# A change to a kernel

A Trainium2 kernel in raw Bass. Each change is traced through the code before it is run; then its result is given, and at the end why.

## The inputs

From the reference program:

~~~python
kernel_name = 'mk_xattn_ffn_d1_seqx_r8_4ef74f'
~~~

The reference program's inputs, by name, type and shape:

~~~text
x: float32 [32, 128, 128]
ctx_1024: float32 [32, 128, 128]
mask_BxS2_bf1: bool [32, 128]
L0_xattn_Wq: float32 [128, 128]
L0_xattn_Wkv: float32 [256, 128]
L0_xattn_Wc: float32 [128, 128]
L0_ffn_router_w: float32 [8, 128]
L0_ffn_w1: float32 [8, 512, 128]
L0_ffn_b1: float32 [8, 512]
L0_ffn_w2: float32 [8, 128, 512]
L0_ffn_b2: float32 [8, 128]
~~~

## The kernel

This version passes the check below. Parts that the changes do not touch are left out, as marked.

~~~python
import math
from contextlib import ExitStack
import concourse.bass as bass
from concourse import mybir
F32 = mybir.dt.float32
BF16 = mybir.dt.bfloat16
U8 = mybir.dt.uint8
I32 = mybir.dt.int32
U32 = mybir.dt.uint32
ALU = mybir.AluOpType
ACT = mybir.ActivationFunctionType
AX = mybir.AxisListType
P = 128
BATCH, SEQ, D = 32, 128, 128
HEADS = 16
HD = D // HEADS
PAIRS = HEADS // 2
GB = 4
GROUPS = BATCH // GB
GT = GB * SEQ
EPS = 1e-5
EXPERTS, FF = 8, 512
FC = FF // P
HALF = P // 2
SLOT = 2 * HD
# ... lines 26 to 28 left out
Q_PARTS = (0, 0, 1, 1, 0, 2)
K_PARTS = (0, 1, 0, 1, 2, 0)
SLOTS = 8
SIDE = 6
PART_DMAS = len(Q_PARTS)
UNITS = HEADS // 4
LAG = 3
LAST_SLOT = BATCH + LAG + 1
# ... lines 37 to 43 stand in the diff
TOPK = 2
REGION = TOKENS + P
ROW = D + 2
# ... lines 47 to 67 left out
RANKS_STEP = 14
ROUTE_STEPS = 20
PAD_CONSTS = 5
# ... lines 71 to 86 stand in the diff
        def sb(name, shape, dt=F32):
            return stack.enter_context(nc.sbuf_tensor(name, shape, dt))
        def ps(name, shape, dt=F32):
            return stack.enter_context(nc.psum_tensor(name, shape, dt))
        def sem(name):
            return stack.enter_context(nc.semaphore(name))
        xw = sb("xw", [P, BATCH, WIDE])
        xs = xw[:, :, 0:D]
        logits = xw[:, :, D:WIDE]
# ... lines 96 to 101 stand in the diff
        wq_c = sb("wq_c", [P, D])
        centre = sb("centre", [P, P])
        wkv_sb = sb("wkv_sb", [P, 2 * D])
# ... lines 105 to 108 left out
        ctx_sb = [sb(f"ctx{i}", [P, GT]) for i in range(RING)]
# ... lines 110 to 118 left out
        xq_t = sb("xq_t", [P, GT])
        qpart = [sb(f"qpart{i}", [P, GT], BF16) for i in range(3)]
        kpart = [sb(f"kpart{i}", [P, GT], BF16) for i in range(3)]
        krest, qrest = sb("krest", [P, GT]), sb("qrest", [P, GT])
        SW = PAIRS * GT // 2
        stacks = sb("stacks", [P, 2 * RING * SW])
        kstack = [stacks[:, (2 * i) * SW:(2 * i + 1) * SW].bitcast(BF16).rearrange("p (i t) -> p i t", i=PAIRS)
                  for i in range(RING)]
        qstack = [stacks[:, (2 * i + 1) * SW:(2 * i + 2) * SW].bitcast(BF16).rearrange("p (i t) -> p i t", i=PAIRS)
                  for i in range(RING)]
        shift = [sb(f"shift{i}", [P, 2 * 4 * PAIRS]) for i in range(2)]
        shift4 = [t[:].rearrange("p (h r i) -> p h r i", h=2, r=4) for t in shift]
        shift_high = [t[:].bitcast(BF16).rearrange("p (c two) -> p c two", two=2)[:, :, 1] for t in shift]
# ... lines 132 to 139 stand in the diff
        denom = sb("denom", [P, HEADS])
        attn_t = sb("attn_t", [P, 2, SEQ])
        y = sb("y", [P, HEADS, HD])
# ... lines 143 to 145 left out
        w2_sb = sb("w2_sb", [P, EXPERTS, FC, D])
# ... lines 147 to 154 left out
        before = sb("before", [P, P], BF16)
# ... lines 156 to 159 left out
        top = [[sb(f"top{k}_{i}", [P, GB]) for i in range(RR)] for k in range(TOPK)]
        index, gap, scaled_gap, ratio = ([sb(f"{name}{i}", [P, GB]) for i in range(RR)] for name in ("index", "gap", "scaled_gap", "ratio"))
        row_f = [sb(f"row_f{i}", [P, TOPK, GB]) for i in range(RR)]
        row_i = [sb(f"row_i{i}", [P, TOPK, GB], U32) for i in range(RR)]
# ... lines 164 to 170 left out
        def carve(region):
            at = [0]
# ... lines 173 to 184 left out
        expert_of, start_of = (lone(TILES).bitcast(I32) for _ in range(2))
        count, done, earlier, ceil_new = (lone(EXPERTS) for _ in range(4))
        floor_ceil = lone(2 * EXPERTS).rearrange("p (e k) -> p e k", k=2)
        ends = [lone(2 * EXPERTS) for _ in range(2)]
# ... lines 189 to 191 left out
        over = lone(2 * EXPERTS * (TOKENS // P)).rearrange("p (e k j) -> p e k j", e=EXPERTS, k=2)
        passed, passed2 = (lone(max(FIRST * EXPERTS, REST * 2 * EXPERTS)) for _ in range(2))
        expert_f, start_f = lone(FIRST), lone(FIRST)
        flat = [probs[i][:] for i in range(2)]
# ... lines 196 to 201 left out
        prep = ps("prep", [P, GT])
        tail = ps("tail", [P, GT])
        heads = ps("heads", [P, GT])
        feed = ps("feed", [P, GT])
        shift_ps = prep[:].bitcast(BF16)[0:2 * 4 * PAIRS, 6 * SEQ:7 * SEQ]
        heads_ps = heads[:, 0:2 * SEQ].rearrange("p (h c) -> p h c", c=VW)
        first_total_ps, total_ps = feed[:, GT - EXPERTS:GT], tail[:, GT - EXPERTS:GT]
        rank_ps = [(tail if r == ROUND - 1 else feed)[:, 0:GB * EXPERTS] for r in range(ROUND)]
        proj_ps = prep[:, PROJ:PROJ + WIDE]
# ... lines 211 to 223 stand in the diff
        router_loaded = sem("router_loaded")
        xt_turned = sem("xt_turned")
        xt_copied = sem("xt_copied")
# ... lines 227 to 230 left out
        mask_prep = sem("mask_prep")
        cleared = sem("cleared")
        terms_stored = sem("terms_stored")
        ctx_loaded = [sem(f"ctx_loaded{i}") for i in range(RING)]
        terms_loaded = sem("terms_loaded")
        k_loaded = sem("k_loaded")
        q_loaded = sem("q_loaded")
        shift_loaded = [sem(f"shift_loaded{i}") for i in range(2)]
        ident_zero = sem("ident_zero")
        ident_made = sem("ident_made")
        pow_set = sem("pow_set")
        iotas_made = sem("iotas_made")
# ... lines 243 to 249 stand in the diff
        values_zero = sem("values_zero")
        values_set = sem("values_set")
# ... lines 252 to 260 left out
        q_split = sem("q_split")
        k_done = sem("k_done")
        k_split = sem("k_split")
# ... lines 264 to 304 left out
        w2_loaded = sem("w2_loaded")
# ... lines 306 to 315 left out
        y_sent = [sem(f"y_sent{i}") for i in range(TRING)]
        found_loaded = [sem(f"found_loaded{i}") for i in range(GROUPS)]
# ... lines 318 to 327 stand in the diff
            eng.wait_ge(terms_loaded, 32 * (g + 1))
            eng.wait_ge(k_loaded, 16 * PART_DMAS * (g + 1))
# ... lines 330 to 332 left out
        def batches(r):
            return slice(GB * r, GB * (r + 1))
        def rows_gone(eng, r):
            eng.wait_ge(rows_sent[r % RR], 16 * TOPK * GB * (r // RR + 1))
        def feeding(s, lag):
            g, off = divmod(s + lag, GB)
            return g if off == 0 and 2 <= g < GROUPS else None
        def turning(s):
            g, off = divmod(s - XT_AT, GB)
            return g if off == 0 and 0 <= g < GROUPS else None
# ... lines 343 to 351 left out
        def table_values(engine, row, t, high):
            return nc.values_load_multi_w_load_instructions(row[0:1, t:min(t + BULK, FIRST if t < FIRST else TILES)], engines=(engine,),
                                                            min_val=0, max_val=high,
                                                            skip_runtime_bounds_check_because="counts of at most TOKENS rows bound it")[1]
        found_d = result_d.rearrange("(k p b) d -> k p b d", k=TOPK, b=BATCH)
# ... lines 357 to 365 stand in the diff
                if g >= RING:
                    sp.wait_ge(sexp_done, UNITS * GB * (g - RING + 1))
                if 0 < g < RING:
# ... lines 369 to 377 stand in the diff
                    tile, parts, src, landed = kstack[g % RING], K_PARTS, kpart[part], k_loaded
                else:
                    sp.wait_ge(q_split, 4 * g + (1, 3, 4)[part])
                    tile, parts, src, landed = qstack[g % RING], Q_PARTS, qpart[part], q_loaded
                for slot in range(len(parts)):
                    if parts[slot] == part:
                        sp.dma_start(tile[slot::SLOTS], src[:]).then_inc(landed, 16)
            def load_shift(n):
                sp.wait_ge(shift_copied, n + 1)
                rows = qstack[n // GB % RING][SIDE::2 * SLOTS]
                sp.dma_start(rows[:, :, n % GB * SEQ:(n % GB + 1) * SEQ], shift_t[n % 2][:]).then_inc(shift_loaded[n % 2], 16)
            load_x(0)
            sp.dma_start(mask_cols8[:], mask_t).then_inc(mask_cols_loaded, 16)
            sp.dma_start(mask_rows8[:], mask).then_inc(masks_loaded, 16)
# ... lines 392 to 416 stand in the diff
                g = feeding(s, 5)
                if g is not None:
                    load_terms(g)
                    load_part(g, 0, "k")
                g = feeding(s, 4)
                if g is not None:
                    load_part(g, 1, "k")
                    load_part(g, 2, "k")
                g = feeding(s, 3)
                if g is not None:
                    load_part(g, 0, "q")
                g = feeding(s, 2)
                if g is not None:
                    load_part(g, 1, "q")
# ... lines 431 to 444 stand in the diff
                    sp.dma_start(b2_sb[:], b2.to_broadcast([P, EXPERTS * D])).then_inc(bias_loaded, 16)
                if s == 17:
                    sp.wait_ge(consts_made, PAD_CONSTS)
                    sp.dma_start(dispatch_d[EXPERTS * REGION:, :], pad_row[:]).then_inc(idle_rows_stored, 16)
            def load_tile(t, r, at):
                if t >= TRING:
                    sp.wait_ge(y_sent[r], ring_count(t - TRING, r))
                sp.dma_start(xg[r], dispatch_d[bass.ds(at, P), :]).then_inc(xg_loaded[r], 16)
# ... lines 453 to 456 left out
            def store_pad(at):
                sp.dma_start(dispatch_d[bass.ds(at, P), :], pad_row[:]).then_inc(pads_sent, 16)
# ... lines 459 to 486 left out
            def store_out(g):
                part = slice(GB * g, GB * (g + 1))
                sp.wait_ge(found_added, 2 * (g + 1))
                sp.dma_start(out[:, part, :], xs[:, part, :]).then_inc(out_stored, 16)
# ... lines 491 to 494 left out
            for g in range(FIRST_GROUPS, GROUPS):
                part = slice(GB * g, GB * (g + 1))
                for k in range(TOPK):
                    sp.dma_start(found[k][:, part, :], found_d[k, :, part, :]).then_inc(found_loaded[g], 16)
            for g in range(FIRST_GROUPS - 1, GROUPS):
                store_out(g)
# ... lines 501 to 506 stand in the diff
            pool.wait_ge(ident_zero, 3)
            for m, fill in ((ident, 1.0), (centre, 1.0 - 1.0 / D), (ident_b, 1.0)):
                nc.gpsimd.affine_select(out=m[:], in_=m[:], compare_op=ALU.not_equal, fill=fill, base=0,
                                        pattern=[[-1, P]], channel_multiplier=1).then_inc(ident_made, 1)
# ... lines 511 to 521 stand in the diff
                nc.gpsimd.tensor_tensor(rstd[:, first:end], var_eps[:, first:end],
                                        minus_half[:].to_broadcast([P, end - first]), ALU.pow).then_inc(ln_rstd, 1)
                pool.wait_ge(ln_rstd, part + 1)
                pool.wait_ge(mask_prep, 1)
                nc.gpsimd.tensor_tensor(qscale[:, first:end], rstd[:, first:end], mask_cols[:, first:end],
                                        ALU.mult).then_inc(ln_scale, 1)
            def scale_rows(g):
# ... lines 529 to 531 left out
                part = slice(GB * g, GB * (g + 1))
                scale = qscale[:, part].rearrange("p (b o) -> p b o", o=1).to_broadcast([P, GB, D])
                nc.gpsimd.tensor_tensor(xq[:], xs[:, part, :], scale, ALU.mult).then_inc(xq_ready, 1)
            def split_low(g, rest, parts, split):
                pool.wait_ge(split, 4 * g + 3)
                nc.gpsimd.tensor_tensor(parts[2][:], rest[:], parts[1][:], ALU.subtract).then_inc(split, 1)
# ... lines 538 to 543 left out
                pool.wait_ge(shift_split, 2 * n + 1)
                nc.gpsimd.tensor_tensor(whole[:, :, 2, :], whole[:, :, 1, :], high[:, :, 1, :], ALU.subtract).then_inc(shift_split, 1)
            def prepare_values(i):
# ... lines 547 to 556 stand in the diff
            split_low(1, krest, kpart, k_split)
            query_scale(2)
            split_low(1, qrest, qpart, q_split)
            def constants():
                nc.gpsimd.iota(iota_i[:], [[1, EXPERTS]], base=EXPERTS, channel_multiplier=0).then_inc(iotas_made, 1)
                nc.gpsimd.iota(place_i[:], [[TOKENS, TOPK], [1, BATCH]], base=0, channel_multiplier=BATCH).then_inc(iotas_made, 1)
                nc.gpsimd.iota(first_row_i[:], [[REGION, EXPERTS]], base=0, channel_multiplier=0).then_inc(iotas_made, 1)
                nc.gpsimd.iota(tile_lim_i[:], [[P - 1, 2], [P, TOKENS // P]], base=0, channel_multiplier=0).then_inc(iotas_made, 1)
                nc.gpsimd.iota(tile_no_i[:], [[1, FIRST]], base=0, channel_multiplier=0).then_inc(iotas_made, 1)
# ... lines 566 to 568 left out
                nc.gpsimd.affine_select(out=before[:], in_=before[:], compare_op=ALU.is_gt, fill=0.0, base=0,
                                        pattern=[[1, P]], channel_multiplier=-1).then_inc(ranks_set, 1)
                pool.wait_ge(iotas_made, 5)
            def row_scale(r):
                at = batches(r)
                pool.wait_ge(ln2_var, r + 1)
                nc.gpsimd.tensor_tensor(rstd2[:, at], var_eps2[:, at],
                                        minus_half[:].to_broadcast([P, GB]), ALU.pow).then_inc(ln2_rstd, 1)
                pool.wait_ge(ln2_rstd, r + 1)
                pool.wait_ge(ln2_minus, r + 1)
                nc.gpsimd.tensor_tensor(offset[:, at], moments2[:, at, 0], rstd2[:, at], ALU.mult).then_inc(offset_made, 1)
# ... lines 580 to 588 left out
            def scale_gap(r):
                routed(pool, r, GAP_STEP)
                pool.wait_ge(ln2_rstd, r + 1)
                nc.gpsimd.tensor_tensor(scaled_gap[r % RR][:], gap[r % RR][:], rstd2[:, batches(r)], ALU.mult).then_inc(gap_scaled, 1)
            def share_ratio(r):
                pool.wait_ge(gap_scaled, r + 1)
                nc.gpsimd.tensor_tensor(ratio[r % RR][:], euler[:].to_broadcast([P, GB]), scaled_gap[r % RR][:], ALU.pow).then_inc(ratio_done, 1)
# ... lines 596 to 613 left out
                    send_ready(r)
                send_row(r, sent[r])
                sent[r] += 1
# ... lines 617 to 625 stand in the diff
                    constants()
                if s in (5, 8):
                    query_scale(3 if s == 5 else 4)
                g = feeding(s, 6)
                if g is not None:
                    scale_rows(g)
                g = feeding(s, 5)
                if g is not None:
                    split_low(g, krest, kpart, k_split)
                g = feeding(s, 3)
                if g is not None:
                    split_low(g, qrest, qpart, q_split)
# ... lines 638 to 649 left out
                for lag, count in SENDS.items():
# ... lines 651 to 673 left out
            def store_tile(t, r, first=False):
# ... lines 675 to 677 left out
                nc.gpsimd.tensor_tensor(wait_taker[:], zero[:], zero[:], ALU.add).then_inc(wait_taken, 1)
# ... lines 679 to 687 left out
        def _(act):
            act.dma_start(wkv_sb[:], wkv_t).then_inc(kv_loaded, 16)
            act.dma_start(ctx_sb[0][:], ctx_t[:, 0:GT]).then_inc(ctx_loaded[0], 16)
            act.dma_start(wq_sb[:], wq_t).then_inc(q_weights_loaded, 16)
            def split_k(g, bank):
# ... lines 693 to 695 left out
                nc.scalar.activation(kpart[0][:], bank[:], ACT.Copy).then_inc(k_split, 1)
            def split_k_rest(g):
                act.wait_ge(k_split, 4 * g + 2)
                nc.scalar.activation(kpart[1][:], krest[:], ACT.Copy).then_inc(k_split, 1)
# ... lines 700 to 704 left out
            def split_q(g, bank):
# ... lines 706 to 708 left out
                nc.scalar.activation(qpart[0][:], bank[:], ACT.Copy).then_inc(q_split, 1)
            def split_q_rest(g):
                act.wait_ge(q_split, 4 * g + 2)
                nc.scalar.activation(qpart[1][:], qrest[:], ACT.Copy).then_inc(q_split, 1)
            def copy_v(g):
# ... lines 714 to 717 left out
                nc.scalar.activation(values_at[g % 2][:, :, :, 0:HD],
                                     feed[:].rearrange("p (x h d) -> p x h d", h=2, d=HD), ACT.Copy).then_inc(v_copied, 1)
# ... lines 720 to 726 left out
            def copy_xt(g):
# ... lines 728 to 730 left out
                nc.scalar.activation(x_t[:], heads[:], ACT.Copy).then_inc(xt_copied, 1)
            def copy_attn(n):
# ... lines 733 to 735 left out
                nc.scalar.activation(attn_t[:].rearrange("p c q -> p (c q)"), tail[:, 0:2 * SEQ], ACT.Copy).then_inc(attn_copied, 1)
# ... lines 737 to 751 left out
            def norm_row(r, b):
# ... lines 753 to 757 left out
                nc.scalar.activation(rows_out[r % RR][:, b, 0, 0:D], xs[:, n, :], ACT.Identity, bias=offset[:, n:n + 1],
# ... lines 759 to 766 left out
            def load_part(side, part):
                if side == "k":
                    act.wait_ge(k_split, 3)
                    tile, parts, src, landed = kstack[0], K_PARTS, kpart[part], k_loaded
                else:
                    act.wait_ge(q_split, (1, 3, 4)[part])
                    tile, parts, src, landed = qstack[0], Q_PARTS, qpart[part], q_loaded
                for slot in range(len(parts)):
                    if parts[slot] == part:
                        act.dma_start(tile[slot::SLOTS], src[:]).then_inc(landed, 16)
            split_k(0, feed)
            act.wait_ge(wq_centred, 1)
            nc.scalar.activation(wq_c[:], heads[:, 0:D], ACT.Copy).then_inc(wq_copied, 1)
            split_k_rest(0)
            copy_xqt(0, prep)
            act.wait_ge(cleared, CLEARS[0])
            load_part("k", 1)
            split_q(0, prep)
            split_q_rest(0)
            load_part("q", 1)
            load_part("q", 2)
            split_k(1, tail)
            copy_xqt(1, heads)
            split_k_rest(1)
            split_q(1, heads)
# ... lines 792 to 799 stand in the diff
                if g is not None:
                    split_k(g, feed)
                g = feeding(s, 5)
                if g is not None:
                    copy_xqt(g, feed)
                g = feeding(s, 4)
# ... lines 806 to 812 left out
                if turning(s) is not None:
                    copy_xt(turning(s))
# ... lines 815 to 820 left out
                if s == 2:
                    act.wait_ge(router_centred, 1)
                    nc.scalar.activation(y_t[:], heads[:, 0:D], ACT.Copy).then_inc(router_set, 1)
                    nc.scalar.activation(ident_wide[:, D:WIDE], heads[:, D:WIDE], ACT.Copy).then_inc(router_set, 1)
                if s == 3:
                    act.wait_ge(router_through, 1)
                    nc.scalar.activation(wc_wide[:, D:WIDE], heads[:, 0:EXPERTS], ACT.Copy).then_inc(wide_set, 1)
# ... lines 828 to 880 left out
        def _(pe):
            def project_k(g, bank):
                ctx_ready(pe, g)
                nc.tensor.matmul(bank[:], wkv_sb[:, 0:D], ctx_sb[g % RING][:], start=True, stop=True).then_inc(k_done, 1)
# ... lines 885 to 889 left out
            def project_q(g, bank):
                pe.wait_ge(xqt_copied, g + 1)
                nc.tensor.matmul(bank[:], wq_c[:], xq_t[:], start=True, stop=True).then_inc(q_done, 1)
# ... lines 893 to 944 left out
            def turn_x(g, n):
                pe.wait_ge(y_ready, n)
                for b in range(GB):
                    last = nc.tensor.transpose(heads[:, b * SEQ:(b + 1) * SEQ], xs[:, GB * g + b, :], ident)
                last.then_inc(xt_turned, 1)
# ... lines 950 to 967 left out
            def rank(r):
# ... lines 969 to 975 left out
                nc.tensor.matmul(rank_ps[r], ones_b[:],
                                 carry[:, r, :].rearrange("p (o e) -> p o e", o=1).to_broadcast([P, GB, EXPERTS]),
                                 start=False, stop=True).then_inc(ranks_done, 1)
            def centre_router():
                pe.wait_ge(out_weights_loaded, 16)
                pe.wait_ge(q_split, 6)
                nc.tensor.transpose(heads[:, 0:D], wc_sb, ident)
                pe.wait_ge(router_loaded, 16)
                nc.tensor.matmul(heads[:, D:WIDE], centre[:], router_sb[:], start=True, stop=True).then_inc(router_centred, 1)
            def route_outputs():
                pe.wait_ge(router_set, 2)
                nc.tensor.matmul(heads[:, 0:EXPERTS], y_t[:], ident_wide[:, D:WIDE], start=True, stop=True).then_inc(router_through, 1)
            pe.wait_ge(kv_loaded, 16)
            project_k(0, feed)
            pe.wait_ge(ident_made, 3)
            pe.wait_ge(q_weights_loaded, 16)
            nc.tensor.matmul(heads[:, 0:D], centre[:], wq_sb[:], start=True, stop=True).then_inc(wq_centred, 1)
            turn_xq(0, prep)
            pe.wait_ge(wq_copied, 1)
# ... lines 995 to 1001 stand in the diff
                if m is not None and m % GB == 0:
                    stack_ready(pe, m // GB)
# ... lines 1004 to 1011 stand in the diff
                    project_k(g, feed)
                g = feeding(s, 5)
                if g is not None:
                    pe.wait_ge(k_split, 4 * g + 2)
                    turn_xq(g, feed)
                scores(m, e, 1)
                r = routing(s, 3)
                if r is not None:
                    if r == 0:
                        pe.wait_ge(ranks_set, 2)
                    pe.wait_ge(q_split, 4 * min(r + 4, GROUPS - 1) + 2)
                    if r == FIRST_ROUNDS:
                        pe.wait_ge(table_steps, 1)
# ... lines 1025 to 1030 stand in the diff
                    attend(a)
                if 0 < s <= BATCH:
                    if s == 1:
                        pe.wait_ge(q_split, 2)
# ... lines 1035 to 1038 left out
                g = feeding(s, 5)
                if g is not None:
                    project_q(g, feed)
                if s % GB == 1 and s // GB < GROUPS:
                    g = s // GB
                    pe.wait_ge(q_split, 4 * min(g + 1, GROUPS - 1) + 2)
                    if g == 0:
                        pe.wait_ge(k_split, 2)
# ... lines 1047 to 1058 left out
                if 0 <= a < BATCH:
                    if a == 0:
                        pe.wait_ge(wide_set, 1)
                    if turning(s) is not None:
                        pe.wait_ge(xt_copied, turning(s) + 1)
# ... lines 1064 to 1098 left out
            pe.wait_ge(w2_loaded, 16 * EXPERTS)
# ... lines 1100 to 1109 left out
                if t and bulk_at(t):
                    experts = table_values(mybir.EngineType.PE, expert_of, t, EXPERTS - 1)
                between(t)
# ... lines 1113 to 1122 stand in the diff
                for n in range(first, end):
                    nc.vector.bn_stats(stats[:, n, :], xs[:, n, :]).then_inc(ln_stats, 1)
            def row_moments(part):
                at = slice(*LN_PARTS[part])
                dve.wait_ge(ln_stats, at.stop)
                nc.vector.tensor_tensor(mean_diff[:, at], stats[:, at, 1], stats[:, at, 4], ALU.subtract).then_inc(ln_moments, 1)
                nc.vector.tensor_tensor(moment_sum[:, at], stats[:, at, 2], stats[:, at, 5], ALU.add).then_inc(ln_moments, 1)
                dve.wait_ge(ln_moments, 4 * part + 2)
                nc.vector.scalar_tensor_tensor(out=diff_sq[:, at], in0=mean_diff[:, at], scalar=0.25, in1=mean_diff[:, at],
                                               op0=ALU.mult, op1=ALU.mult).then_inc(ln_moments, 1)
                nc.vector.tensor_scalar(moment_sum[:, at], moment_sum[:, at], 1.0 / D, EPS,
                                        ALU.mult, ALU.add).then_inc(ln_moments, 1)
                dve.wait_ge(ln_moments, 4 * part + 4)
                nc.vector.tensor_tensor(var_eps[:, at], moment_sum[:, at], diff_sq[:, at], ALU.add).then_inc(ln_var, 1)
            def split_rest(g, bank, rest, parts, split):
                dve.wait_ge(split, 4 * g + 1)
                nc.vector.tensor_tensor(rest[:], bank[:], parts[0][:], ALU.subtract).then_inc(split, 1)
            def take_max(n, u):
# ... lines 1141 to 1146 left out
                nc.vector.tensor_reduce(shift4[n % 2][:, hp, 0, 4 * m:4 * m + 4], smax[hp][:], AX.X, ALU.max,
                                        negate=True).then_inc(max_taken, 1)
            def normalise(n):
                dve.wait_ge(heads_done, n + 1)
                nc.vector.reciprocal(denom[:], heads_ps[:, :, HD]).then_inc(denom_done, 1)
# ... lines 1152 to 1154 left out
                nc.vector.tensor_tensor(y[:], heads_ps[:, :, 0:HD],
                                        denom[:].rearrange("p (h o) -> p h o", o=1).to_broadcast([P, HEADS, HD]),
                                        ALU.mult).then_inc(y_ready, 1)
            def row_stats2(n):
                dve.wait_ge(resid_done, n + 1)
                nc.vector.bn_stats(stats2[:, n, :], xs[:, n, :]).then_inc(ln2_stats, 1)
# ... lines 1161 to 1163 left out
            def row_var2(r):
                at = batches(r)
                dve.wait_ge(ln2_moments, at.stop)
                nc.vector.tensor_scalar(moments2[:, at, 0], moments2[:, at, 0], -1.0, None, ALU.mult).then_inc(ln2_minus, 1)
                nc.vector.tensor_scalar(var_eps2[:, at], moments2[:, at, 1], EPS, None, ALU.add).then_inc(ln2_var, 1)
# ... lines 1169 to 1172 left out
            def top_of(r, k):
                i, src = r % RR, (logits[:, batches(r), :], masked[r % RR][:])[k]
# ... lines 1175 to 1178 left out
                nc.vector.tensor_reduce(top[k][i][:], src, AX.X, ALU.max).then_inc(route_steps[i], 1)
            def mark_equal(r, k):
                i, src = r % RR, (logits[:, batches(r), :], masked[r % RR][:])[k]
                routed(dve, r, (1, 7)[k])
                nc.vector.tensor_tensor(tmp8[i][:], src, wide(top[k], r), ALU.is_equal).then_inc(route_steps[i], 1)
            def mark_number(r, k):
                i = r % RR
                routed(dve, r, (2, 8)[k])
                nc.vector.scalar_tensor_tensor(out=tmp8[i][:], in0=tmp8[i][:], scalar=-float(EXPERTS), in1=ids(),
                                               op0=ALU.mult, op1=ALU.add).then_inc(route_steps[i], 1)
            def first_number(r, k):
                i = r % RR
                routed(dve, r, (3, 9)[k])
                nc.vector.tensor_reduce(index[i][:], tmp8[i][:], AX.X, ALU.min).then_inc(route_steps[i], 1)
            def choose(r, k):
                i = r % RR
                routed(dve, r, (4, 10)[k])
                nc.vector.scalar_tensor_tensor(out=chosen[i][:, k], in0=ids(), scalar=-float(EXPERTS), in1=wide(index, r),
                                               op0=ALU.add, op1=ALU.is_equal).then_inc(route_steps[i], 1)
            def mask_first(r):
                i = r % RR
                routed(dve, r, 5)
                nc.vector.scalar_tensor_tensor(out=masked[i][:], in0=chosen[i][:, 0], scalar=-3.0e38, in1=logits[:, batches(r), :],
                                               op0=ALU.mult, op1=ALU.add).then_inc(route_steps[i], 1)
            def pick(r):
                routed(dve, r, PICKED_STEP - 1)
                nc.vector.tensor_tensor(picked[:, batches(r), :], chosen[r % RR][:, 0], chosen[r % RR][:, 1],
                                        ALU.add).then_inc(route_steps[r % RR], 1)
            def top_gap(r):
                routed(dve, r, 7)
                nc.vector.tensor_tensor(gap[r % RR][:], top[1][r % RR][:], top[0][r % RR][:], ALU.subtract).then_inc(route_steps[r % RR], 1)
            def sum_round(r):
                routed(dve, r, PICKED_STEP)
                nc.vector.tensor_reduce(round_sum[:], picked[:, batches(r), :].rearrange("p b e -> p e b"), AX.X,
                                        ALU.add).then_inc(summed, 1)
            def carry_on(r):
# ... lines 1215 to 1217 left out
                nc.vector.tensor_tensor(carry[:, r + 1, :], carry[:, r, :], round_sum[:], ALU.add).then_inc(carried, 1)
            def row_ranks(r):
                i = r % RR
                dve.wait_ge(ranks_done, r + 1)
                nc.vector.tensor_tensor(tmp8[i][:], rank_ps[r].rearrange("p (b e) -> p b e", b=GB),
                                        first_row[:].rearrange("p (o e) -> p o e", o=1).to_broadcast([P, GB, EXPERTS]),
                                        ALU.add).then_inc(route_steps[i], 1)
            def row_terms(r):
# ... lines 1226 to 1229 left out
                nc.vector.tensor_tensor(both, both, ranks, ALU.mult).then_inc(route_steps[i], 1)
            def row_numbers(r):
                i = r % RR
                routed(dve, r, RANKS_STEP + 1)
                nc.vector.tensor_reduce(row_f[i][:].rearrange("p k b -> p (k b)"), chosen[i][:].rearrange("p k b e -> p (k b) e"), AX.X,
                                        ALU.add).then_inc(route_steps[i], 1)
# ... lines 1236 to 1239 left out
            def share_sum(r):
                i = r % RR
                dve.wait_ge(ratio_done, r + 1)
                nc.vector.tensor_scalar(index[i][:], ratio[i][:], 1.0, None, ALU.add).then_inc(route_steps[i], 1)
# ... lines 1244 to 1249 left out
            def share_second(r):
                i = r % RR
                routed(dve, r, ROUTE_STEPS - 1)
                nc.vector.tensor_tensor(rows_out[i][:, :, 1, D], rows_out[i][:, :, 0, D], ratio[i][:], ALU.mult).then_inc(route_steps[i], 1)
            steps = [0]
            def step(ins):
                steps[0] += 1
                ins.then_inc(mask_prep, 1)
            def first_rows():
                dve.wait_ge(ln_scale, 1)
                scale = qscale[:, 0:GB].rearrange("p (b o) -> p b o", o=1).to_broadcast([P, GB, D])
                nc.vector.tensor_tensor(xq[:], xs[:, 0:GB, :], scale, ALU.mult).then_inc(xq_ready, 1)
# ... lines 1262 to 1291 stand in the diff
                ins.then_inc(consts_made, 1)
                dve.wait_ge(consts_made, consts[0])
# ... lines 1294 to 1298 left out
            def spread(t, n):
                return t.rearrange("p (e o) -> p e o", o=1).to_broadcast([1, t.shape[1], n])
            def by_tile(t, n):
                return t.rearrange("p (o e) -> p o e", o=1).to_broadcast([1, n, t.shape[1]])
            def first(t):
                return t[:, 0:FIRST * EXPERTS].rearrange("p (t e) -> p t e", e=EXPERTS)
            def rest(t):
                return t[:, 0:REST * 2 * EXPERTS].rearrange("p (t e) -> p t e", e=2 * EXPERTS)
            def hop(n, by, width):
                a, b = ends[n % 2], ends[(n + 1) % 2]
                link(nc.vector.tensor_copy(b[:, 0:by], a[:, 0:by]))
                link(nc.vector.tensor_tensor(b[:, by:width], a[:, by:width], a[:, 0:width - by], ALU.add))
            def table_first(part):
                whole = floor_ceil[:, :, 1]
                if part == 0:
# ... lines 1314 to 1317 left out
                    link(nc.vector.tensor_reduce(floor_ceil, over, AX.X, ALU.add))
                    link(nc.vector.tensor_copy(ends[0][:, 0:EXPERTS], whole))
                    hop(0, 1, EXPERTS)
                if part == 1:
# ... lines 1322 to 1324 left out
                    link(nc.vector.tensor_scalar(earlier, earlier, -1.0, float(FIRST), ALU.mult, ALU.add))
                    link(nc.vector.scalar_tensor_tensor(out=done, in0=earlier, scalar=0.0, in1=whole, op0=ALU.max, op1=ALU.min))
                if part == 2:
                    link(nc.vector.tensor_scalar(steps_at[:, 0:EXPERTS], whole, -float(P), float(REGION), ALU.mult, ALU.add))
                    link(nc.vector.tensor_tensor(first(passed), spread(tile_no, EXPERTS), by_tile(ends[1][:, 0:EXPERTS], FIRST), ALU.is_ge))
                    link(nc.vector.tensor_reduce(expert_f, first(passed), AX.X, ALU.add))
                    link(nc.vector.tensor_copy(expert_of[:, 0:FIRST], expert_f))
                    link(nc.vector.tensor_tensor(first(passed2), first(passed), by_tile(steps_at[:, 0:EXPERTS], FIRST), ALU.mult))
                    link(nc.vector.tensor_reduce(start_f, first(passed2), AX.X, ALU.add))
                    link(nc.vector.scalar_tensor_tensor(out=start_of[:, 0:FIRST], in0=tile_no, scalar=float(P), in1=start_f,
                                                        op0=ALU.mult, op1=ALU.add))
# ... lines 1336 to 1350 stand in the diff
                if s == 7:
                    dve.wait_ge(iotas_made, 5)
# ... lines 1353 to 1357 left out
                    assert consts[0] == PAD_CONSTS
# ... lines 1359 to 1363 left out
                if r is not None:
                    mark_number(r, 1)
# ... lines 1366 to 1374 stand in the diff
                if r is not None:
                    top_of(r, 0)
# ... lines 1377 to 1393 left out
                g = feeding(s, 6)
                if g is not None:
                    split_rest(g, feed, krest, kpart, k_split)
# ... lines 1397 to 1420 left out
                if m < BATCH:
                    take_max(m, 3)
# ... lines 1423 to 1428 stand in the diff
                if r is not None:
                    first_number(r, 0)
                r = routing(s, 2)
# ... lines 1432 to 1490 left out
            def norm_rows(r):
                dve.wait_ge(offset_made, r + 1)
                rows_gone(dve, r - RR)
                for b in range(GB):
                    n = GB * r + b
                    nc.vector.tensor_scalar(rows_out[r % RR][:, b, 0, 0:D], xs[:, n, :], rstd2[:, n:n + 1], offset[:, n:n + 1],
                                            ALU.mult, ALU.add).then_inc(rows_normed, 1)
# ... lines 1498 to 1544 left out
            def add_found(g):
                part = slice(GB * g, GB * (g + 1))
                dve.wait_ge(found_loaded[g], 32)
                for k in range(TOPK):
                    nc.vector.tensor_tensor(xs[:, part, :], xs[:, part, :], found[k][:, part, :], ALU.add).then_inc(found_added, 1)
                    if not k:
                        dve.wait_ge(found_added, 2 * g + 1)
            def add_bias(t, i, e):
# ... lines 1553 to 1556 left out
                nc.vector.tensor_tensor(biased[i].rearrange("p (c t) -> p c t", c=FC),
                                        up_ps[i].rearrange("p (c t) -> p c t", c=FC), bias, ALU.add).then_inc(bias_added, 1)
            def sum_y(t, i, e):
# ... lines 1560 to 1562 left out
                nc.vector.tensor_tensor(y_sum[i], down_ps[i], b2_sb[:, bass.ds(e * D, D)], ALU.add).then_inc(y_summed, 1)
# ... lines 1564 to 1614 left out
~~~

## The check

Each version is built for the chip and then run in the instruction-level simulator with its race detector on. The run must end, and the outputs must be finite and agree with the reference within bounds. A version can fail by a data race, a semaphore race, a deadlock, NaN or inf, wrong values, a read of memory that it has not written, or a refusal by the build. The simulator fills memory that was never written with NaN and refuses most reads of bytes that still belong to an earlier tile.

## Change 1, to the kernel above

~~~diff
--- before.py
+++ after.py
@@ -37,7 +37,7 @@
 ROUND = BATCH // GB
 RR = 3
 ROUTE_AT = 2 * GB + 1
-SENDS = {1: 1, 2: 2, 3: 3, 4: 2}
+SENDS = {2: 2, 3: 2, 4: 2, 5: 2}
 SENDS_LAST = {0: 3, 1: 3, 2: 2}
 RING = 3
 TOKENS = BATCH * SEQ
@@ -71,16 +71,8 @@
 FIRST_STEPS = 20
 PADS_STEP = FIRST_STEPS + 2
 TABLE_STEPS = FIRST_STEPS + 30
-BF16_ONE = 0x3F80
-def bf16_parts(value):
-    import numpy as np
-    rest, parts = np.float32(value), []
-    for _ in range(3):
-        bits = np.array(rest, np.float32).view(np.uint32)
-        top = np.array((int(bits) & 0xFFFF0000), np.uint32).view(np.float32)
-        parts.append(float(top))
-        rest = np.float32(rest - top)
-    return parts
+MASKED = -(2.0 ** 60)
+TWO_ONES = 1.0 + 0x3F80 / 2.0 ** 23
 def xattn_ffn(nc, x, ctx_t, mask, mask_t, wq_t, wkv_t, wc_t, router_t, w1_t, b1, w2_t, b2, out):
     stack = ExitStack()
     with stack:
@@ -96,6 +88,9 @@
         x_t = sb("x_t", [P, GT])
         mask_rows8 = sb("mask_rows8", [GROUPS, GT], U8)
         mask_rows = sb("mask_rows", [GROUPS, GT], BF16)
+        mask_fill = sb("mask_fill", [GROUPS, GT], BF16)
+        one_rows = sb("one_rows", [P, SLOTS])
+        one_col = sb("one_col", [P, 1])
         mask_cols8 = sb("mask_cols8", [P, BATCH], U8)
         mask_cols = sb("mask_cols", [P, BATCH])
         wq_sb = sb("wq_sb", [P, D])
@@ -132,8 +127,6 @@
         high4 = [t.rearrange("p (h r i) -> p h r i", h=2, r=4) for t in shift_high]
         shift_t = [sb(f"shift_t{i}", [2 * 4 * PAIRS, SEQ], BF16) for i in range(2)]
         probs = [sb(f"probs{i}", [P, HEADS * SEQ]) for i in range(2)]
-        key_terms, query_terms = (t[0:GROUPS, :].bitcast(BF16)[:, 0:SLOTS * GT].rearrange("g (s t) -> g s t", s=SLOTS)
-                                  for t in probs)
         values = [sb(f"values{i}", [P, GB, HEADS, 2 * VW]) for i in range(2)]
         values_at = [t[:].rearrange("p b (i h) c -> p (b i) (h c)", h=2).rearrange("p x (f w) -> p x f w", w=VW)[:, :, 0:4:3, :]
                      for t in values]
@@ -211,13 +204,13 @@
         up_ps = [smax[i][:].rearrange("p i q -> p (i q)") for i in range(2)]
         down_ps = [sexp[i][:].rearrange("p i q -> p (i q)")[:, 0:D] for i in range(2)]
         xg_ps = [prep[:, 0:P], heads[:, 0:P]]
-        key_terms_d = nc.dram_tensor("key_terms_d", [GROUPS, 2, SLOTS, GT], BF16, kind="Internal").ap()
-        query_terms_d = nc.dram_tensor("query_terms_d", [GROUPS, 2, SLOTS, GT], BF16, kind="Internal").ap()
+        mask_fill_d = nc.dram_tensor("mask_fill_d", [GROUPS, GT], BF16, kind="Internal").ap()
+        mask_rows_d = nc.dram_tensor("mask_rows_d", [GROUPS, GT], BF16, kind="Internal").ap()
         dispatch_d = nc.dram_tensor("dispatch_d", [EXPERTS * REGION + P, ROW], F32, kind="Internal").ap()
         result_d = nc.dram_tensor("result_d", [TOPK * TOKENS, D], F32, kind="Internal").ap()
         masks_loaded = sem("masks_loaded")
         mask_cols_loaded = sem("mask_cols_loaded")
-        x_loaded = [sem(f"x_loaded{i}") for i in range(5)]
+        x_loaded = [sem(f"x_loaded{i}") for i in range(GROUPS)]
         kv_loaded = sem("kv_loaded")
         q_weights_loaded = sem("q_weights_loaded")
         out_weights_loaded = sem("out_weights_loaded")
@@ -243,7 +236,8 @@
         before_set = sem("before_set")
         ranks_set = sem("ranks_set")
         shift_cleared = sem("shift_cleared")
-        terms_cleared = sem("terms_cleared")
+        one_rows_set = sem("one_rows_set")
+        one_col_set = sem("one_col_set")
         centre_set = sem("centre_set")
         wq_centred = sem("wq_centred")
         wq_copied = sem("wq_copied")
@@ -318,10 +312,9 @@
         found_added = sem("found_added")
         out_stored = sem("out_stored")
         assert EXPERTS == GROUPS
-        neg = bf16_parts(-1e9)
         LN_PARTS = ((0, GB), (GB, 2 * GB), (2 * GB, 3 * GB), (3 * GB, 4 * GB), (4 * GB, BATCH))
-        MASK_STEPS = 8
-        CLEARS = (1, 3, 7)
+        MASK_STEPS = 3
+        CLEARS = (2, 4, 6)
         def ctx_ready(eng, g):
             eng.wait_ge(ctx_loaded[g % RING], 16 * (g // RING + 1))
         def stack_ready(eng, g):
@@ -357,9 +350,9 @@
         block = stack.enter_context(nc.Block())
         @block.sync
         def _(sp):
-            def load_x(part):
-                at = slice(*LN_PARTS[part])
-                sp.dma_start(xs[:, at, :], x[:, at, :]).then_inc(x_loaded[part], 16)
+            def load_x(g):
+                at = slice(GB * g, GB * (g + 1))
+                sp.dma_start(xs[:, at, :], x[:, at, :]).then_inc(x_loaded[g], 16)
             def load_ctx(g):
                 sp.dma_start(ctx_sb[g % RING][:], ctx_t[:, g * GT:(g + 1) * GT]).then_inc(ctx_loaded[g % RING], 16)
             def load_terms(g):
@@ -369,9 +362,9 @@
                     sp.wait_ge(cleared, CLEARS[g])
                 if g:
                     sp.wait_ge(terms_loaded, 32 * g)
-                for tile, terms in ((kstack[g % RING], key_terms_d), (qstack[g % RING], query_terms_d)):
-                    src = terms[g].rearrange("h s t -> (h s) t").rearrange("s (o t) -> s o t", o=1)
-                    sp.dma_start(tile[SIDE::SLOTS], src.to_broadcast([2 * SLOTS, PAIRS, GT])).then_inc(terms_loaded, 16)
+                for tile, terms in ((kstack[g % RING], mask_fill_d), (qstack[g % RING], mask_rows_d)):
+                    src = terms[g:g + 1, :].rearrange("a (o t) -> a o t", o=1)
+                    sp.dma_start(tile[SIDE + SLOTS::HALF], src.to_broadcast([2, PAIRS, GT])).then_inc(terms_loaded, 16)
             def load_part(g, part, side):
                 if side == "k":
                     sp.wait_ge(k_split, 4 * g + (1, 3, 4)[part])
@@ -392,25 +385,25 @@
             sp.wait_ge(x_loaded[0], 16)
             load_x(1)
             load_ctx(1)
+            sp.wait_ge(mask_prep, MASK_STEPS)
+            sp.dma_start(mask_fill_d, mask_fill[:]).then_inc(terms_stored, 16)
+            sp.dma_start(mask_rows_d, mask_rows[:]).then_inc(terms_stored, 16)
             sp.wait_ge(cleared, CLEARS[0])
             load_part(0, 0, "k")
-            sp.wait_ge(mask_prep, MASK_STEPS)
-            for h in range(2):
-                sp.dma_start(key_terms_d[:, h], key_terms).then_inc(terms_stored, 16)
-                sp.dma_start(query_terms_d[:, h], query_terms).then_inc(terms_stored, 16)
+            load_x(2)
             load_part(0, 2, "k")
+            sp.wait_ge(terms_stored, 32)
+            load_terms(0)
             load_part(0, 0, "q")
-            sp.wait_ge(terms_stored, 64)
-            load_terms(0)
+            load_part(0, 2, "q")
             sp.dma_start(wc_sb, wc_t).then_inc(out_weights_loaded, 16)
             sp.dma_start(router_sb[:], router_t).then_inc(router_loaded, 16)
             sp.wait_ge(cleared, CLEARS[1])
             load_part(1, 0, "k")
-            load_x(2)
-            load_ctx(2)
+            load_terms(1)
             load_part(1, 1, "k")
             load_part(1, 2, "k")
-            load_terms(1)
+            load_ctx(2)
             for part in range(3):
                 load_part(1, part, "q")
             for s in range(BATCH + 1):
@@ -431,14 +424,15 @@
                     load_part(g, 2, "q")
                 if s:
                     load_shift(s - 1)
-                if s in (1, 2):
+                if 1 <= s <= 5:
                     load_x(s + 2)
-                g = feeding(s, 10)
+                g = feeding(s, 11)
                 if g is not None and g >= RING:
                     sp.wait_ge(v_done, g - RING + 1)
                     load_ctx(g)
-                if s % GB == GB - 1:
-                    sp.dma_start(w2_sb[:, s // GB:s // GB + 1], w2_t[:, s // GB:s // GB + 1]).then_inc(w2_loaded, 16)
+                if s and s % GB == 0:
+                    e = s // GB - 1
+                    sp.dma_start(w2_sb[:, e:e + 1], w2_t[:, e:e + 1]).then_inc(w2_loaded, 16)
                 if s == 9:
                     sp.dma_start(b1_cols[:], b1.rearrange("o (c p) -> p (o c)", p=P), allow_slow_non_contiguous=True).then_inc(bias_loaded, 16)
                 if s == 13:
@@ -501,6 +495,10 @@
             sp.wait_ge(out_stored, 16 * GROUPS)
         @block.gpsimd
         def _(pool):
+            nc.gpsimd.memset(one_rows[:], 0.0).then_inc(one_rows_set, 1)
+            pool.wait_ge(one_rows_set, 1)
+            nc.gpsimd.affine_select(out=one_rows[:], in_=one_rows[:], compare_op=ALU.not_equal, fill=TWO_ONES, base=-SIDE,
+                                    pattern=[[-2 * SLOTS, SLOTS]], channel_multiplier=1).then_inc(one_rows_set, 1)
             nc.gpsimd.memset(ident[:], 0.0).then_inc(ident_zero, 1)
             nc.gpsimd.memset(ident_b[:], 0.0).then_inc(ident_zero, 1)
             nc.gpsimd.memset(centre[:], -1.0 / D).then_inc(ident_zero, 1)
@@ -511,11 +509,12 @@
             nc.gpsimd.memset(minus_half[:], -0.5).then_inc(pow_set, 1)
             nc.gpsimd.memset(zero[:], 0.0).then_inc(pow_set, 1)
             nc.gpsimd.memset(euler[:], math.e).then_inc(pow_set, 1)
-            nc.gpsimd.memset(stacks[:, 0:2 * SW].bitcast(U32), 0).then_inc(cleared, 1)
             pool.wait_ge(pow_set, 3)
-            def clear_piece(n):
-                at = slice(4 * SW + n * SW // 2, 4 * SW + (n + 1) * SW // 2)
-                nc.gpsimd.memset(stacks[:, at].bitcast(U32), 0).then_inc(cleared, 1)
+            def set_keys(i):
+                pool.wait_ge(one_col_set, 1)
+                nc.gpsimd.tensor_copy(stacks[:, 2 * i * SW:(2 * i + 1) * SW], one_col[:].to_broadcast([P, SW])).then_inc(cleared, 1)
+            def clear_queries(i):
+                nc.gpsimd.memset(stacks[:, (2 * i + 1) * SW:(2 * i + 2) * SW].bitcast(U32), 0).then_inc(cleared, 1)
             def query_scale(part):
                 first, end = LN_PARTS[part]
                 pool.wait_ge(ln_var, part + 1)
@@ -547,10 +546,12 @@
                 nc.gpsimd.memset(values[i][:], 0.0).then_inc(values_zero, 1)
                 pool.wait_ge(values_zero, i + 1)
                 nc.gpsimd.memset(values_at[i][:, :, :, HD:HD + 1], 1.0).then_inc(values_set, 1)
+            set_keys(0)
+            clear_queries(0)
             query_scale(0)
-            nc.gpsimd.memset(stacks[:, 2 * SW:3 * SW].bitcast(U32), 0).then_inc(cleared, 1)
+            set_keys(1)
             split_low(0, krest, kpart, k_split)
-            nc.gpsimd.memset(stacks[:, 3 * SW:4 * SW].bitcast(U32), 0).then_inc(cleared, 1)
+            clear_queries(1)
             query_scale(1)
             scale_rows(1)
             prepare_values(0)
@@ -617,9 +618,10 @@
             for s in range(LAST_SLOT + 1):
                 if 0 < s <= BATCH:
                     split_shift(s - 1)
-                if s in (1, 2, 3):
-                    for n in ((0,), (1,), (2, 3))[s - 1]:
-                        clear_piece(n)
+                if s == 1:
+                    set_keys(2)
+                if s == 2:
+                    clear_queries(2)
                 if s == 4:
                     prepare_values(1)
                 if s == 6:
@@ -792,8 +794,6 @@
             split_q_rest(1)
             for s in range(LAST_SLOT + 1):
                 e, a, p = s - LAG, s - LAG - 1, s - LAG - 2
-                if e == 0:
-                    act.wait_ge(terms_stored, 64)
                 if 0 <= e < BATCH:
                     exp(e, 0)
                 g = feeding(s, 6)
@@ -995,7 +995,6 @@
             project_q(0, prep)
             project_k(1, tail)
             turn_xq(1, heads)
-            project_q(1, heads)
             for s in range(LAST_SLOT + 1):
                 m, e = s if s < BATCH else None, s - LAG if 0 <= s - LAG < BATCH else None
                 a, p = s - LAG - 1, s - LAG - 2
@@ -1004,8 +1003,8 @@
                 if e is not None:
                     pe.wait_ge(shift_loaded[e % 2], 16 * (e // 2 + 1))
                 scores(m, e, 0)
-                if turning(s) is not None:
-                    turn_x(turning(s), min(a, BATCH))
+                if s == 0:
+                    project_q(1, heads)
                 g = feeding(s, 6)
                 if g is not None:
                     pe.wait_ge(v_copied, g - 1)
@@ -1025,6 +1024,8 @@
                     elif r == FIRST_ROUNDS - 1:
                         pe.wait_ge(v_copied, GROUPS)
                     rank(r)
+                if turning(s) is not None:
+                    turn_x(turning(s), min(a, BATCH))
                 if 0 <= a < BATCH:
                     if a == 0:
                         pe.wait_ge(k_split, 6)
@@ -1113,10 +1114,8 @@
             down(TILES - 1, (TILES - 1) % 2, experts[in_bulk(TILES - 1)])
         @block.vector
         def _(dve):
-            ones_two = (BF16_ONE << 16) | BF16_ONE
-            nc.vector.memset(key_terms[:, 0:5:2, :].bitcast(U32), ones_two).then_inc(terms_cleared, 1)
-            nc.vector.memset(key_terms[:, 6:8, :].bitcast(U32), 0).then_inc(terms_cleared, 1)
-            nc.vector.memset(query_terms.bitcast(U32), 0).then_inc(terms_cleared, 1)
+            dve.wait_ge(one_rows_set, 2)
+            nc.vector.tensor_reduce(one_col[:], one_rows[:], AX.X, ALU.max).then_inc(one_col_set, 1)
             for i in range(2):
                 nc.vector.memset(shift[i][:], 0.0).then_inc(shift_cleared, 1)
             def row_stats(first, end):
@@ -1262,30 +1261,26 @@
             def first_low():
                 dve.wait_ge(q_split, 3)
                 nc.vector.tensor_tensor(qpart[2][:], qrest[:], qpart[1][:], ALU.subtract).then_inc(q_split, 1)
-            dve.wait_ge(mask_cols_loaded, 16)
-            step(nc.vector.tensor_scalar(mask_cols[:], mask_cols8[:], float(HD) ** -0.5, None, ALU.mult))
             dve.wait_ge(x_loaded[0], 16)
             row_stats(0, GB)
             row_moments(0)
+            dve.wait_ge(mask_cols_loaded, 16)
+            step(nc.vector.tensor_scalar(mask_cols[:], mask_cols8[:], float(HD) ** -0.5, None, ALU.mult))
             dve.wait_ge(masks_loaded, 16)
+            step(nc.vector.tensor_scalar(mask_fill[:], mask_rows8[:], -MASKED, MASKED, ALU.mult, ALU.add))
             step(nc.vector.tensor_copy(mask_rows[:], mask_rows8[:]))
+            assert steps[0] == MASK_STEPS
             first_rows()
             split_rest(0, feed, krest, kpart, k_split)
-            dve.wait_ge(mask_prep, 2)
-            dve.wait_ge(terms_cleared, 3)
-            for s in range(3):
-                step(nc.vector.tensor_scalar(key_terms[:, 2 * s + 1, :], mask_rows[:], -neg[s], neg[s], ALU.mult, ALU.add))
-                step(nc.vector.tensor_copy(query_terms[:, 2 * s + 1, :], mask_rows[:]))
-            assert steps[0] == MASK_STEPS
             dve.wait_ge(x_loaded[1], 16)
             row_stats(GB, 2 * GB)
             row_moments(1)
             split_rest(0, prep, qrest, qpart, q_split)
             first_low()
-            split_rest(1, tail, krest, kpart, k_split)
             dve.wait_ge(x_loaded[2], 16)
             row_stats(2 * GB, 3 * GB)
             row_moments(2)
+            split_rest(1, tail, krest, kpart, k_split)
             consts = [0]
             def const(ins):
                 consts[0] += 1
@@ -1336,15 +1331,13 @@
                     assert table[0] == FIRST_STEPS, table[0]
             def stat_row(s, u):
                 if 3 <= s <= 7:
-                    if u == 0 and s < 5:
+                    if u == 0:
                         dve.wait_ge(x_loaded[s], 16)
                     row_stats(GB * s + u, GB * s + u + 1)
             for s in range(LAST_SLOT + 1):
                 m, a, p = s, s - LAG - 1, s - LAG - 2
                 if m < BATCH:
                     take_max(m, 0)
-                if s == 0:
-                    split_rest(1, heads, qrest, qpart, q_split)
                 if s == 8:
                     row_moments(4)
                 stat_row(s, 0)
@@ -1366,9 +1359,6 @@
                 r = routing(s, 1)
                 if r is not None:
                     choose(r, 0)
-                g = feeding(s, 4)
-                if g is not None:
-                    split_rest(g, feed, qrest, qpart, q_split)
                 if 0 <= p - 1 < BATCH:
                     row_stats2(p - 1)
                 r = routing(s, 0)
@@ -1423,6 +1413,11 @@
                 stat_row(s, 3)
                 if s == 3:
                     row_moments(3)
+                if s == 0:
+                    split_rest(1, heads, qrest, qpart, q_split)
+                g = feeding(s, 5)
+                if g is not None:
+                    split_rest(g, feed, qrest, qpart, q_split)
                 if late:
                     share_second(routing(s, 4))
                 r = routing(s, 0)
~~~

### Trace

1. The diff, hunk by hunk.
- Constants: SENDS becomes {2:2, 3:2, 4:2, 5:2}. `bf16_parts` goes; MASKED = -(2^60) and TWO_ONES arrive.
- SBUF: `mask_fill`, `one_rows`, `one_col` are added. The `key_terms` and `query_terms` views over `probs` go.
- DRAM: `mask_fill_d` and `mask_rows_d`, both [8, 512], replace the term tensors. `x_loaded` grows to 8 semaphores, and `one_rows_set` and `one_col_set` replace `terms_cleared`.
- MASK_STEPS becomes 3 and CLEARS (2, 4, 6).
- SP: `load_x` goes by group; `load_terms` writes rows 14 and 78 only; the prologue is reordered and gains `load_part(0, 2, "q")`; the ctx and w2 slots move.
- Pool: builds `one_rows`; `set_keys` and `clear_queries` replace the memsets of `stacks`.
- ACT: one `terms_stored` wait goes.
- PE: `project_q(1, heads)` moves from the prologue into slot 0, and `turn_x` moves within its slot.
- DVE: `one_col`, three mask steps, and moved `split_rest` and `row_stats` waits.

2. Do the key ones have the right bits? TWO_ONES adds 0x3F80 units of 2^-23 to 1.0, so the fp32 word is 0x3F803F80, two bf16 ones. The select expression is -6 + p - 16j, so `one_rows[6+16j, j]` gets the fill for j = 0..7. The max along X gives `one_col` = TWO_ONES on partitions 6, 22, ..., 118 and 0 elsewhere. The shift rows `[SIDE::2 * SLOTS]` are the same eight partitions. Row r = 3 of a shift comes from `memset(shift[i][:], 0.0)`, so on the printed lines a key one there multiplies 0. Pool waits `one_rows_set` 1 before the select, DVE waits 2, and Pool waits `one_col_set` 1. The bits and the order hold.

3. Mask rows: `mask*2^60 - 2^60` is 0 or -2^60, exact in bf16. `tile[14::64]` names partitions 14 and 78, and the source is broadcast to [2, 8, 512], which matches. The odd side rows 30, 46 and so on are zero in the queries from `clear_queries`. The stores wait `mask_prep` 3, and `load_terms(0)` follows `terms_stored` 32, which is two stores of 16. This closes.

4. The old `load_terms` also zeroed the shift rows of the query stack. What does batch 12 read there now? It reads ring slot 0, columns 0..127, holding the shift of batch 0. The max pass then gives max + s0, and the new shift is -(m12 + s0). The exponent's top is m12 - m12 - s0 = m0. This is one constant per query, so it cancels in the division by the denominator. A valid query has its own index unmasked, since both sides use the same mask, so 2^60 does not enter a shift. The size of the scores is not printed, but ordinary ones stay finite. The read of the stale row is ordered by the earlier `shift_loaded` wait on PE. No wrong value is shown.

5. Clears: Pool reaches `cleared` 1, 2 (stack 0) and 3, 4 (stack 1) before its loop, 5 at s = 1 and 6 at s = 2. SP waits 2 for group 0 and 4 for group 1. `load_terms(2)` runs at s = 3 (3 + 5 = 8) and waits 6. Pool's slot 2 needs the shift split of batch 1, which needs scores of batch 1 only. No cycle appears.

6. x loads: groups 0, 1, 2 come in the prologue and 3..7 at s = 1..5. DVE waits `x_loaded[s]` at s = 3..7, one semaphore each. `row_moments(4)` at s = 8 has 32 stats. The count is right.

7. The moved projection: `project_q(1, heads)` follows `scores(0, None, 0)`, which needs only group 0's stack. ACT's `split_q(1, heads)` stands before its loop, and ACT's first exp is at s = 3, so PE slot 0 does not need ACT's loop. DVE takes the rest at the end of slot 0. Pool's `split_low(1, qrest, ...)` waits there before its loop, and `take_max(0, ...)` does not depend on Pool's loop. No deadlock is seen.

8. Who loads the query parts of group 0? Before, SP issued k0, k2, q0 and ACT issued k1, q1, q2: every part once. SP now issues `load_part(0, 0, "q")` and then `load_part(0, 2, "q")`. ACT's printed prologue, outside every hunk, still has `load_part("q", 1)` and `load_part("q", 2)`. Is part 2 written twice? Q_PARTS = (0, 0, 1, 1, 0, 2) holds a 2 only at slot 5. SP runs `sp.dma_start(tile[5::8], qpart[2][:])` with tile = `qstack[0]`; ACT runs `act.dma_start(tile[5::8], qpart[2][:])` with `qstack[0]`. Both write partitions 5, 13, ..., 125 over all 8 pairs and 512 columns.

9. Does anything order the two? SP waits `q_split` 4*0 + 4 = 4, and ACT waits (1, 3, 4)[2] = 4. Both waits are met by `first_low` on DVE. After that neither queue waits on the other's `q_loaded` before issuing. The Trainium skill's DMA page says DMAs from SP and ACT interleave on the same 16 engines, and that only a wait on the first one's completion semaphore orders a second. No such wait stands there. The bytes are equal, but the writes overlap unordered.

10. The count as well: group 0 now adds 3 + 2 + 1 + 1 = 7 DMAs, so `q_loaded` reaches 112. The readiness test is `16 * PART_DMAS * (g + 1)`; PART_DMAS is 6, so a query-side wait of that form asks for 96. The exact query line is left out. Any six of seven could meet it, even with a needed part still in flight, and group 1's 192 would be exceeded by 16. That is a semaphore fault too, but it shows at PE's wait, after both DMAs have been issued.

11. Weighing: the masks, ones, clears and x loads close. The duplicate load of part 2 is certain on every schedule, and its first symptom is two unordered writes to slot-5 rows of `qstack[0]`. The surplus on `q_loaded` comes behind it, at the consumer's wait. The forecast is a data race, with a semaphore race as the next likeliest label.

Verdict before the run: it fails with a data race (chance of passing: 4 in 100).

### Result

The version failed with a data race.

~~~text
RaceCondition: Single-core race (core 0)
WRITE(stacks) without proper synchronization with prior op WRITE(stacks) that updates q_loaded to 80, but this WRITE only waited on q_loaded >= 0. Both are SDMA packets (numbered per (queue, engine) ring, over the whole run, in the order their producers registered them): prior is packets on HWDGE queue of SP (qSPDynamicHW) engines 0,1,2,3,4,5,6,7,8,9,10,11,12,13,14,15 (#17 on engine 0); current is packets on HWDGE queue of Activation (qActDynamicHW) engines 0,1,2,3,4,5,6,7,8,9,10,11,12,13,14,15 (#7 on engine 0): different DMA queues, and nothing but a waited semaphore orders packets across que [cut]
Prior Instruction I-77 :  SP DMACopy wait:S[q_split]>=4 out=[dt.bfloat16@stacks_set+126976:[[196608, 16], [512, 8], [1, 512]]] in=[dt.bfloat16@qpart2_set:[[512, 128], [1, 1], [1, 512]]] queue=qSPDynamicHW mode=Copy oob_is_err=True cce_op=AluOpType.bypass single_packet=False ant_dge_precooked=False  update:S[q_loaded]+=16
Current Instruction I-2645 : ACT DMACopy wait:S[q_split]>=4 out=[dt.bfloat16@stacks_set+126976:[[196608, 16], [512, 8], [1, 512]]] in=[dt.bfloat16@qpart2_set:[[512, 128], [1, 1], [1, 512]]] queue=qActDynamicHW mode=Copy oob_is_err=True cce_op=AluOpType.bypass single_packet=False ant_dge_precooked=False  update:S[q_loaded]+=16
~~~

## Trying a fix

Steps 8 and 9 found this: I-77 on SP and I-2645 on ACT both write `qpart2` into `stacks` at +126976 after `q_split` 4, unordered. One issuer must go. Dropping ACT's old call keeps SP's new one and restores the six DMAs of step 10.

~~~diff
--- before.py
+++ after.py
@@ -787,5 +787,4 @@
             split_q_rest(0)
             load_part("q", 1)
-            load_part("q", 2)
             split_k(1, tail)
             copy_xqt(1, heads)
~~~

Each query part of group 0 is then loaded once: SP brings parts 0 and 2, ACT part 1, so `q_loaded` gains 96. ACT loses its wait for `q_split` 4; its next write of `qpart` likely waits for `q_loaded`, which covers SP's DMA. The remaining risk is a hidden fault in the moved query work, above all `split_rest` at lag 5 against ACT's left-out slot lines. A pass is still the likelier end. Chance of passing: 77 in 100.

The patched version passed the check.

The run confirms that one writer for part 2 of group 0 is enough, and that the moved query work hid no second fault in the simulator; the patched version was not run on a chip. The patch cures the fault and adds no order. It gives up ACT's issue of that part. Deleting SP's new call would also leave one writer and six copies, at the cost of that line of the change; that version was not run. The forecast's wait before the next `qpart` write was a guess at left-out lines.

## Why change 1 failed

The deciding rule, printed in the message and stated on the Trainium skill's DMA page, is that only a waited semaphore orders packets of different queues. Before the change no wait was needed between these copies: SP issued query part 0 of group 0 and ACT issued parts 1 and 2, so each row had one writer.

On a chip the two writes carry equal bytes, so the pair alone would do no harm if both land before a reader. The seventh increment could let a query-side wait for 96 pass with a needed copy in flight. The query wait is left out, so chip harm is unclear; not run.

The trace in hindsight. The forecast of a data race was right. Steps 8 and 9 decided it. Recounted, the numbers of step 10 hold: 3 + 2 + 1 + 1 = 7 copies, 112 against 96, and 208 against 192 after group 1. Its claim that both copies of part 2 have been issued by PE's wait need not hold: SP's four copies and ACT's two of part 1 already make 96, which can be reached before ACT issues its copy of part 2. The patched version does not have this surplus. Step 10 rested on the left-out query wait, and step 4 on unprinted score sizes. The passing run, which keeps the new masks, clears and moved projection, settles the doubts of steps 2 to 7 for the simulator only.

To carry over. When a change adds a load to one DMA queue, list the loads of every other queue, unchanged ones included. Check that each destination has one writer, or that a waited semaphore stands between its writers, and that the increments still add up to the waited constant.
